# A change to a kernel

A Trainium2 kernel in raw Bass. Each change is traced through the code before it is run; then its result is given, and at the end why.

## The inputs

The reference program's inputs, by name, type and shape:

~~~text
x: float32 [64, 32, 512]
ctx_768: float32 [64, 257, 384]
L0_xattn_Wq: float32 [512, 1024]
L0_xattn_Wk: float32 [384, 1024]
L0_xattn_Wv: float32 [384, 1024]
L0_xattn_Wo: float32 [1024, 512]
L0_xattn_bo: float32 [512]
L0_attn_Wq: float32 [512, 1024]
L0_attn_Wk: float32 [512, 1024]
L0_attn_Wv: float32 [512, 1024]
L0_attn_Wo: float32 [1024, 512]
L0_attn_rel_bias_emb: float32 [32, 16]
L0_ffn_clip_x: float32 [1]
L0_ffn_clip_down: float32 [1]
L0_ffn_w_gate: float32 [1408, 512]
L0_ffn_w_up: float32 [1408, 512]
L0_ffn_w_down: float32 [512, 1408]
~~~

## The kernel

This version passes the check below. Parts that the changes do not touch are left out, as marked.

~~~python
from contextlib import ExitStack
import concourse.bass as bass
import numpy as np
from concourse import mybir
ALU = mybir.AluOpType
ACT = mybir.ActivationFunctionType
F32 = mybir.dt.float32
F32R = mybir.dt.float32r
BF16 = mybir.dt.bfloat16
I32 = mybir.dt.int32
AX_X = mybir.AxisListType.X
P = 128
EPS = 1e-5
RSQRT_SEED = 0x5F3759DF
ROUND = 1.5 * 2.0 ** 23
BUCKETS = 32
class Places:
    def __init__(self, nc, at):
        self.nc, self.at, self.end, self.where = nc, at, nc.sbuf_usable_end, {}
    def __call__(self, name, shape, dtype):
        size = int(np.prod(shape[1:])) * mybir.dt.size(dtype)
        self.where[name] = self.at
        t = self.nc.alloc_sbuf_tensor_at(name, shape, dtype, offset=self.at)
        self.at += -(-size // 32) * 32
        assert self.at <= self.end, (name, self.at, self.end)
        return t
def project_units():
    u = [(("XT", 0, i), ("s0", "s1", "t0", "t1")[i]) for i in range(4)]
    u += [(("WK", 0, c), ("q0", "q1", "o1")[c]) for c in range(3)]
    for s in range(4):
        u += [(("Q", s, j), ("o0", "o1")[j % 2]) for j in range(2)]
        u.append((("Q", s, 2), "o0"))
        if s == 0:
            u += [(("WK", 1, c), ("s0", "s1", "t0")[c]) for c in range(3)] + [(("RT",), "t1")]
        u.append((("Q", s, 3), "o1"))
        for gp in range(2):
            if gp:
                u += [(("Q", s, j), ("o0", "o1")[j % 2]) for j in range(4, 8)]
                if s < 3:
                    u += [(("XT", s + 1, i), ("s0", "s1", "t0", "t1")[i]) for i in range(4)]
                else:
                    u += [(("CT", "start", c), ("t0", "t1")[c]) for c in range(2)]
            for h4 in range(4):
                u += [(("QK", s, 4 * gp + h4, c, par), (("q0", "q1"), ("s0", "s1"), ("t0", "t1"))[c][par])
                      for c in range(3) for par in range(2)]
# ... lines 46 to 51 left out
def cross_units(section):
    u = []
    for b in range(4):
        u += [(("S", b, rg), ("s0", "s1", "q0", "q1")[rg]) for rg in range(4)]
# ... lines 56 to 68 left out
def split_only(units):
    return [u for u in units if u[0][0] in ("XT", "Q", "WK", "CT", "PT", "W")]
def split_only2(units):
    return [u for u in units if u[0][0] in ("XT", "A2")]
def bucket_one_hot(queries, keys, copies, together):
    hot = np.zeros((together, BUCKETS, keys // together, copies * queries), np.float32)
    half, exact = BUCKETS // 2, BUCKETS // 4
    for q in range(queries):
        for k in range(keys):
            far = abs(k - q)
            n = far
            if far >= exact:
                n = exact
                while n < half - 1 and far * far >= exact * exact << (n + 1 - exact):
                    n += 1
            hot[k % together, n + half * (k > q), k // together, q::queries] = 1.0
    return hot.reshape(together * BUCKETS, keys // together, copies * queries)
CHUNK_AT = (2, 4, 6, 7)
def self_units(group_chunks):
    u = [(("XT", 0, i), ("s0", "s1", "t0", "t1")[i]) for i in range(4)]
    u += [(("Q", 0, 0), "q0"), (("BIAS",), "t0")]
    chunk = 0
    for s in range(4):
# ... lines 92 to 105 stand in the diff
            if i == 0:
                u.append((("V2", s, 2, 0), "q0"))
            if i == 1:
                u.append((("V2", s, 3, 0), "q0"))
            if i == 2 and s < 3:
                u += [(("XT", s + 1, k), ("t1", "q0", "q1", "o0")[k]) for k in range(4)]
            if i == 3 and s < 3:
                u.append((("Q", s + 1, 0), "q0"))
            u.append((("WO2", s, i), "t0"))
            if i == 0:
                u.append((("V2", s, 2, 1), "q1"))
            if i == 1:
                u.append((("V2", s, 3, 1), "q1"))
    return u
def x_units():
    return [(("XQ", 0), "q0"), (("XQ", 1), "q1")]
def gate_up_units(last=False):
    u = [((w, i), (("s0", "s1", "t0"), ("o0", "o1", "t1"))[w == "U"][i % 3]) for i in range(11) for w in "GU"]
    return u + (x_units() if not last else [])
def down_units():
    u = []
    for n in range(4):
        u += [(("DN", n, m), (("q0", "q1", "t0", "t1"), ("s0", "s1", "o0", "o1"))[n % 2][m]) for m in range(4)]
# ... lines 129 to 136 left out
def build_kernel(nc, x, ctx_768, Wq, Wk, Wv, Wo, bo, a_Wq, a_Wk, a_Wv, a_Wo, rel_emb, clip_x, clip_down,
                 w_gate, w_up, w_down, out):
    NB, SQ, D = x.shape
    SK, DC = ctx_768.shape[1:]
    INNER = Wq.shape[1]
    HEADS, DH = 16, 64
    assert INNER == HEADS * DH and SQ == 32 and SK == 2 * P + 1
    TOK = NB * SQ
# ... lines 145 to 152 left out
    hot_dram = nc.inline_tensor(bucket_one_hot(SQ, SQ, P // SQ, P // BUCKETS), name="bucket_one_hot").ap()
# ... lines 154 to 158 left out
    with ctx:
        def sem(name):
            return ctx.enter_context(nc.semaphore(name))
        BANKS = ["s0", "s1", "t0", "t1", "o0", "o1", "q0", "q1"]
# ... lines 163 to 182 left out
        PHASES = sb.at
        GROUP = 4
        GROUPS = TILES // GROUP
        WIDE = GROUP * P
        HB = 4 * KC * SQ
        raw = sb("raw", [P, 4, 4, HB], F32)
        wq_raw = nc.alloc_sbuf_tensor_at("wq_raw", [P, KD, INNER], F32, offset=PHASES)
        MIXED = sb.at
        qk = sb("qk", [P, 2, 4, KC, 4, P], F32R)
        HEADWORK = sb.at
        probs = [sb(f"probs{i}", [P, 4, SKP], F32) for i in range(2)]
        pT = sb("pT", [P, 2, 2, 512], F32R)
        cT1_at = sb.at
        cT1 = sb("cT1", [P, 2, KC, SKP], F32R)
        c_nat1 = sb("c_nat1", [P, 2, 2, DC], F32R)
        oT = sb("oT", [P, KC, HEADS, 4, SQ], F32)
# ... lines 199 to 206 left out
        assert early.at <= HEADWORK
        wkT = early("wkT", [P, 2, KI, DC], F32R)
        qT = early("qT", [P, 2, KI, GROUP, P], F32R)
        STAGED = early.at
        assert sb.at <= STAGED
# ... lines 212 to 218 left out
        wo_raw = nc.alloc_sbuf_tensor_at("wo_raw", [P, KI, D], F32, offset=sb.at)
# ... lines 220 to 223 left out
        assert sb.at >= early.where["x_in"]
        cT0_at = sb.at
        cT0 = sb("cT0", [P, 2, KC, SKP], F32R)
        c_nat0 = sb("c_nat0", [P, 2, 2, DC], F32R)
        assert sb.at >= early.where["x_nrm4"]
        sb.at = max(sb.at, early.at)
# ... lines 230 to 235 left out
        qk_dram = nc.dram_tensor("qk_by_tile", [TILES, P, 4, 4, HB], F32, kind="Internal").ap()
# ... lines 237 to 239 left out
        def low_part(name, shape):
            w2_raw[name] = nc.alloc_sbuf_tensor_at(f"w2{name}_raw", shape, F32, offset=sb.at)
# ... lines 242 to 250 left out
        q2 = [sb(f"q2_{i}", [P, GROUP, P], F32) for i in range(2)]
        k2 = [sb(f"k2_{i}", [P, GROUP, P], F32) for i in range(2)]
        pr2 = sb("pr2", [P, GROUP, HEADS, SQ], F32)
        pT2 = [sb(f"pT2_{i}", [P, HEADS, SQ], F32) for i in range(2)]
        sb.at += 2 * HEADS * SQ * 4
        v2 = [sb(f"v2_{i}", [P, INNER], F32) for i in range(2)]
        spare = Places(nc, sb.where["v2_1"])
        w_stage = nc.alloc_sbuf_tensor_at("w_stage", [P, 2, D], F32, offset=spare.at)
        wd_stage = spare("wd_stage", [P, HID], F32)
        w_nat = nc.alloc_sbuf_tensor_at("w_nat", [P, 2, D], BF16, offset=spare.at)
# ... lines 261 to 263 left out
        assert spare.at <= sb.at
        bias = sb("bias", [P, HEADS, SQ], F32)
        x_res2 = sb("x_res2", [P, D], F32)
        assert sb.at == CT0_AT
# ... lines 268 to 276 left out
        chosen = nc.alloc_sbuf_tensor_at("chosen", [P, SQ // KPB, P], F32, offset=CT1_AT)
        emb = nc.alloc_sbuf_tensor_at("emb", [P, KPB * HEADS], F32, offset=CT1_AT + P * SQ // KPB * 4)
# ... lines 279 to 293 left out
        assert sb.at <= CT0_AT + 2 * WIDE * KD * 4 and KD == NCH
# ... lines 295 to 297 left out
        assert spare.at <= sb.where["row"]
# ... lines 299 to 308 left out
        WQ_PARTS = (slice(0, 256), slice(256, 512), slice(512, 1024))
# ... lines 310 to 384 left out
        class Stage:
            def __init__(self, start, sections):
                self.sections, self.end = {}, dict(start)
                for name, units, t0, turns in sections:
                    places, per = numbered(units)[0], total((units, 1))
                    at = {b: self.end[b] - per[b] * t0 for b in BANKS}
                    self.sections[name] = (places, per, at)
                    self.end = {b: self.end[b] + per[b] * turns for b in BANKS}
            def __call__(self, unit, t=0, section="first"):
                places, _, _ = self.sections[section]
                b, n = places[unit]
                return b, self.before(b, t, section, n)
            def before(self, b, t, section, n=0):
                _, per, at = self.sections[section]
                return per[b] * t + (at[b] + n)
# ... lines 400 to 416 left out
        def empty(pe, place):
            b, n = place
            pe.wait_ge(drained[b], n + 1)
            return bank[b], filled[b]
        def full(eng, place):
            b, n = place
            eng.wait_ge(filled[b], n + 1)
            return bank[b], drained[b]
        def taken(eng, place):
            b, n = place
            eng.wait_ge(drained[b], n + 2)
# ... lines 428 to 430 left out
        def pe_group_x(pe, s):
            for i in range(GROUP):
                pe.wait_ge(s_xp, GROUP * s + i + 1)
                ps, done = empty(pe, project(("XT", s, i)))
# ... lines 435 to 437 left out
        def pe_group_q(pe, s, j):
            if j == 0:
                for i in range(GROUP):
                    taken(pe, project(("XT", s, i)))
            if s == 0 and j in (2, 4):
                pe.wait_ge(s_wqlo, j // 2 + 1)
            ps, done = empty(pe, project(("Q", s, j)))
# ... lines 445 to 449 left out
        def pe_first_q(pe):
            for i in range(GROUP):
                pe.wait_ge(copied[project(("XT", 0, i))[0]], SPLIT1(("XT", 0, i), 0, "project")[1] + 1)
            ps, done = empty(pe, project(("Q", 0, 0)))
            for part, moving in ((0, 0), (1, 0), (0, 1)):
                if part:
                    pe.wait_ge(s_wqlo, 1)
                if moving:
                    for i in range(GROUP):
                        taken(pe, project(("XT", 0, i)))
# ... lines 460 to 463 left out
        def pe_group_qk(pe, s, j):
            taken(pe, project(("Q", s, j)))
            if (s, j) == (0, 0):
                for r in range(2):
                    for c in range(KC):
                        taken(pe, project(("WK", r, c)))
            for c in range(KC):
                places = [empty(pe, project(("QK", s, j, c, par))) for par in range(2)]
                for part, moving in PARTS:
                    for par in range(2):
                        r = slice(64 * par, 64 * par + 64)
                        m = pe.matmul(places[par][0][:], wkT[r, part, j, c * P:(c + 1) * P], qT[r, moving, j, :, :],
                                      start=(part, moving) == (0, 0), stop=part == 1)
                        if part == 1:
                            m.then_inc(places[par][1], 1)
        def pe_start_weights(pe, r):
            pe.wait_ge(s_wk[r], 16)
            for c in range(KC):
                ps, done = empty(pe, project(("WK", r, c)))
# ... lines 483 to 488 left out
            ps, done = empty(pe, project(("RT",)))
# ... lines 490 to 516 left out
        def pe_ctxT_chunk(pe, place, keys, c):
            ps, done = empty(pe, place)
# ... lines 519 to 526 left out
        def wait_chunk(pe, t, b, section, c):
            if b:
                taken(pe, U1(("CT", b - 1, c), t, section))
# ... lines 530 to 532 left out
        def pe_scores(pe, t, b, rg, section):
# ... lines 534 to 537 left out
            ps, done = empty(pe, U1(("S", b, rg), t, section))
# ... lines 539 to 546 left out
        def pe_probsT(pe, t, b, section):
            pe.wait_ge(s_scaled, 8 * t + 2 * b)
            pe.wait_ge(s_normed, 8 * t + 2 * b)
            for k in range(2):
                ps, done = empty(pe, U1(("PT", b, k), t, section))
# ... lines 552 to 554 left out
        def pe_pv(pe, t, b, m, section):
            if m == 0:
                for k in range(2):
                    taken(pe, U1(("PT", b, k), t, section))
                pe.wait_ge(s_nat, 4 * t + b)
            ps, done = empty(pe, U1(("PV", b, m), t, section))
# ... lines 561 to 565 left out
        def pe_wv(pe, t, n, section):
            if n == 0:
                pe.wait_ge(s_wvo, 32)
                for m in range(KC):
                    taken(pe, U1(("PV", 0, m), t, section))
            ps, done = empty(pe, U1(("W", n), t, section))
            for h4 in range(4):
                for c in range(KC):
                    for par in range(2):
                        head, slot = 8 * n + 2 * h4 + par, (2 * n + par) * 4 + h4
                        i = pe.matmul(ps[64 * par:64 * par + 64, h4 * P:(h4 + 1) * P],
                                      wv[:, c, head * DH:(head + 1) * DH], oT[:, c, slot, :, :],
                                      start=c == 0, stop=c == KC - 1)
            i.then_inc(done, 1)
        def pe_wo(pe, t, section):
            pe.wait_ge(s_wolo, 4)
            for n in range(2):
                taken(pe, U1(("W", n), t, section))
            ps, done = empty(pe, U1(("WO",), t, section))
# ... lines 585 to 632 left out
        def act_high(act, place, out, in_):
            ps, _ = full(act, place)
# ... lines 635 to 643 left out
        def act_group_q(act, s, j):
            ps, _ = full(act, project(("Q", s, j)))
            nc.scalar.activation(flat(qT[:, 0, j, :, :]), ps[:], ACT.Copy,
                                 scale=QSCALE).then_inc(copied[project(("Q", s, j))[0]], 1)
        def act_group_qk(act, s, j):
            wait_slot(act, s, j)
            for c in range(KC):
                ps, free = full(act, project(("QK", s, j, c, 0)))
                nc.scalar.activation(staged[:, j % 4, :, 0, c * P:(c + 1) * P], tokens_of(ps), ACT.Copy).then_inc(free, 1)
# ... lines 653 to 656 left out
        def act_start_weights(act, r):
# ... lines 658 to 660 left out
            if r:
                ps, free = full(act, project(("RT",)))
                nc.scalar.activation(flat(rem_all[:]), ps[:, 0:KC * NB], ACT.Copy).then_inc(free, 1)
        def act_qk_high(act, t, rg):
            act.wait_ge(s_qraw, 16 * t + 16)
            nc.scalar.activation(qk[:, 0, rg, :, :, :].rearrange("p c b (h q) -> p h (c b) q", h=4),
                                 raw[:, :, rg, :].rearrange("p h (a q) -> p h a q", q=SQ), ACT.Copy).then_inc(s_qhi, 1)
        def act_last_scalars(act, t, b, section):
            if section == "first" and b == 0:
                taken(act, project(("RT",)))
            elif b == 0:
                act.wait_ge(drained["o1"], U1.before("o1", t, section, 1))
            elif section != "first" or b > 1:
                taken(act, U1(("PV", b - 1, 2), t, section))
# ... lines 675 to 717 left out
        def act_cross_tile(act, t, section):
            begun, more = section != "first", section != "last"
            def exp(b, rg):
                bk, _ = U1(("S", b, rg), t, section)
                act.wait_ge(s_max, 16 * t + (4 * b + rg + 1))
                nc.scalar.activation(probs[b % 2][:, rg, 0:SK], bank[bk][:, 0:SK], ACT.Exp, bias=nmax[:, rg:rg + 1],
# ... lines 724 to 813 left out
        def pool_first_self_norm(pool):
            G = nc.gpsimd
# ... lines 816 to 818 left out
            G.tensor_scalar(wide, var, EPS, None, ALU.add).then_inc(s_root, 1)
# ... lines 820 to 834 left out
        def rsqrt_of(ch, stats, ln, tiles):
# ... lines 836 to 839 left out
            ch.step(V.tensor_tensor(mean, stat(1), stat(4), ALU.add))
            ch.step(V.tensor_tensor(spread, stat(1), stat(4), ALU.subtract))
            ch.link(V.tensor_tensor(var, stat(2), stat(5), ALU.add))
            ch.step(V.tensor_scalar(mean, mean, 0.5, None, ALU.mult))
            ch.link(V.scalar_tensor_tensor(spread, spread, 0.25, spread, ALU.mult, ALU.mult))
            ch.link(V.scalar_tensor_tensor(var, var, 1.0 / D, spread, ALU.mult, ALU.add))
            ch.link(V.tensor_scalar(var, var, EPS, None, ALU.add))
            ch.step(V.tensor_scalar(half, var, 0.5, None, ALU.mult))
            ch.link(V.tensor_scalar(r.bitcast(I32), var.bitcast(I32), -0.5, float(RSQRT_SEED), ALU.mult, ALU.add))
            for _ in range(3):
                ch.link(V.tensor_tensor(y, r, r, ALU.mult))
                ch.link(V.scalar_tensor_tensor(y, y, -1.0, half, ALU.mult, ALU.mult))
                ch.link(V.scalar_tensor_tensor(r, y, 1.5, r, ALU.add, ALU.mult))
        def dve_group_rsqrt(dve, s):
            ch = Chain(dve, steps_before(s) + GROUP, s_lnp)
            rsqrt_of(ch, group_stats, group_ln, slice(0, GROUP))
# ... lines 856 to 864 left out
        def dve_group_q(dve, s, j):
            bk, _ = project(("Q", s, j))
            dve.wait_ge(copied[bk], SPLIT1(("Q", s, j), 0, "project")[1] + 1)
            nc.vector.scalar_tensor_tensor(flat(qT[:, 1, j, :, :]), bank[bk][:], QSCALE, flat(qT[:, 0, j, :, :]).bitcast(F32),
                                           ALU.mult, ALU.subtract).then_inc(drained[bk], 1)
        def dve_group_qk(dve, s, j):
            wait_slot(dve, s, j)
            for c in range(KC):
                ps, free = full(dve, project(("QK", s, j, c, 1)))
                nc.vector.tensor_copy(staged[:, j % 4, :, 1, c * P:(c + 1) * P], tokens_of(ps)).then_inc(free, 1)
# ... lines 875 to 883 left out
        def dve_qk_low(dve, t, rg, section=None):
            if section:
                full(dve, U1(("S", 3, rg), t - 1, section))
            dve.wait_ge(s_qhi, 4 * t + (rg + 1))
            part = [qk[:, i, rg, :, :, :].rearrange("p c b (h q) -> p h (c b) q", h=4) for i in range(2)]
            nc.vector.tensor_tensor(part[1], raw[:, :, rg, :].rearrange("p h (a q) -> p h a q", q=SQ), part[0].bitcast(F32),
                                    ALU.subtract).then_inc(s_qlo, 1)
        def dve_project_all(dve):
# ... lines 892 to 900 left out
            for s in range(GROUPS):
# ... lines 902 to 911 left out
                for j in range(4, 8):
# ... lines 913 to 915 left out
                    if s < GROUPS - 1 and j == 5:
                        for i in range(GROUP):
                            full(dve, project(("XT", s, i)))
# ... lines 919 to 939 left out
        def dve_wv(dve, t, n, section):
            part = slice(4 * n, 4 * n + 4)
            dve_cross_low(dve, ("W", n), t, section, flat(aT_low[:, part, :]), flat(aT_high[:, part, :]), 512)
        def dve_attended(dve, t, b, m, section):
            if m == 0:
                dve.wait_ge(s_last, 4 * t + b)
            ps, free = full(dve, U1(("PV", b, m), t, section))
            nc.vector.tensor_scalar(oT[:, m, :, (b - 1) % 4, :], ps[:].rearrange("p (s q) -> p s q", q=SQ),
                                    c_last[:, (b - 1) % 2, m:m + 1], None, ALU.add).then_inc(free, 1)
        def dve_x_out(dve, t, section):
            ps, free = full(dve, U1(("WO",), t, section))
            dve.wait_ge(s_xb, t)
            dve.wait_ge(s_out, 16 * t)
            nc.vector.tensor_tensor(x_out[:], ps[:], x_res[:], ALU.add).then_inc(free, 1)
        def dve_cross_tile(dve, t, section):
            begun, more = section != "first", section != "last"
            def row_max(b, rg):
                ps, _ = full(dve, U1(("S", b, rg), t, section))
                nc.vector.tensor_reduce(nmax[:, rg:rg + 1], ps[:, 0:SK], AX_X, ALU.max, negate=True).then_inc(s_max, 1)
            def inverse(b, rg):
                taken(dve, U1(("S", b, rg), t, section))
# ... lines 961 to 986 left out
            for b in range(0 if begun else 1, 4):
# ... lines 988 to 1036 left out
                if not more and b == 1:
                    dve_first_self_stats(dve, slice(0, 2))
                if not more and b == 2:
                    dve_first_self_stats(dve, slice(2, 4))
# ... lines 1041 to 1052 left out
        def pool_less_last(pool, t, b):
            i = b % 2
            pool.wait_ge(s_ctx[i], 64 * t + 32 * (b // 2 + 1))
            row_ = last_row[i][:].rearrange("p (a d) -> p a d", a=1).to_broadcast([P, 2, DC])
            nc.gpsimd.tensor_tensor(c_raw[i][:], c_raw[i][:], row_, ALU.subtract).then_inc(s_sub, 1)
        def pool_split(pool, t, b, section):
            i = b % 2
            if b > 1 or (b == 1 and section != "first"):
                full(pool, U1(("PV", b - 1, 2), t, section))
            elif b == 1:
                full(pool, project(("QK", GROUPS - 1, 7, KC - 1, 1)))
            elif section == "first":
                full(pool, project(("XT", GROUPS - 1, GROUP - 1)))
# ... lines 1066 to 1068 left out
            G = nc.gpsimd
            G.tensor_tensor(flat(c_nat[i][:, 0, :, :]), flat(c_raw[i][:]), zero.to_broadcast([P, 2 * DC]),
                            ALU.add).then_inc(s_chi, 1)
# ... lines 1072 to 1074 left out
        def pool_bias(pool, t):
            pool.wait_ge(s_wvo, 32)
            pool.wait_ge(s_xres, 16 * t)
            nc.gpsimd.tensor_tensor(x_res[:], x_res[:], bo_all[:], ALU.add).then_inc(s_xb, 1)
        def pool_qk_low(pool, t, rg):
            pool.wait_ge(s_qhi, 4 * t + (rg + 1))
            part = [qk[:, i, rg, :, :, :].rearrange("p c b (h q) -> p h (c b) q", h=4) for i in range(2)]
            nc.gpsimd.tensor_tensor(part[1], raw[:, :, rg, :].rearrange("p h (a q) -> p h a q", q=SQ),
# ... lines 1083 to 1104 left out
        def load_ctx(sp, batch, ahead):
# ... lines 1106 to 1108 left out
            last = keys[:, 2 * P:SK, :].rearrange("a k d -> (a k) d").to_broadcast([P, DC])
# ... lines 1110 to 1116 left out
        def sp_project_all(sp):
# ... lines 1118 to 1123 left out
            def load_wk(r):
                half = slice(512 * r, 512 * r + 512)
# ... lines 1126 to 1132 left out
            for i, clip in enumerate((clip_x, clip_down)):
                sp.dma_start(clips[:, i:i + 1], clip.rearrange("(a n) -> a n", a=1).to_broadcast([P, 1])).then_inc(s_clip, 16)
# ... lines 1135 to 1138 left out
            for s in range(GROUPS):
# ... lines 1140 to 1144 left out
                for j in range(8):
                    for c in range(KC):
                        for par in range(2):
                            taken(sp, project(("QK", s, j, c, par)))
                    pair = qk_dram[GROUP * s:GROUP * (s + 1), :, j % 4, 2 * (j // 4):2 * (j // 4) + 2, :]
                    sp.dma_start(pair.rearrange("t p r n -> p t (r n)"),
                                 staged[:, j % 4, :, :, :].rearrange("p t r n -> p t (r n)")).then_inc(s_staged[j % 4], 16)
                    if (s, j) == (GROUPS - 1, 4):
                        full(sp, project(("CT", "start", 2)))
# ... lines 1154 to 1161 left out
            full(sp, U1(("CT", 0, 2), 0, "first"))
# ... lines 1163 to 1166 left out
            sp.dma_start(bo_all[:], bo.rearrange("(a n) -> a n", a=1).to_broadcast([P, D])).then_inc(s_wvo, 16)
# ... lines 1168 to 1171 left out
        def sp_cross_tile(sp, t, section):
# ... lines 1173 to 1185 left out
            if not more:
                taken(sp, U1(("S", 3, 3), t, section))
# ... lines 1188 to 1191 left out
        def sp_x1(sp, t, section):
            taken(sp, U1(("WO",), t, section))
# ... lines 1194 to 1204 left out
        def own(unit):
            return U2(unit, 0, "self")
        def pe_self_x(pe, s, tiles=range(GROUP)):
            for i in tiles:
                pe.wait_ge(s_xp, GROUP * (GROUPS + s) + i + 1)
                ps, done = empty(pe, own(("XT", s, i)))
                for k in range(KD):
                    m = pe.transpose(ps[:, k * P:(k + 1) * P], x_in2[:, i, k * P:(k + 1) * P], ident[:])
                m.then_inc(done, 1)
        def pe_wide(pe, unit, w, j):
            ps, done = empty(pe, own(unit))
            for k in range(KD):
                for part, moving in PARTS:
                    m = pe.matmul(ps[:], (w2_high[w], w2_low[w])[part][:, k, j * P:(j + 1) * P], xnT2[:, moving, k, :, :],
                                  start=(k, part, moving) == (0, 0, 0), stop=(k, part) == (KD - 1, 1))
            m.then_inc(done, 1)
        def pe_self_q(pe, s, j):
            if j == 0:
                for i in range(GROUP):
                    taken(pe, own(("XT", s, i)))
            if (s, j) == (0, 0):
                pe.wait_ge(s_wlow, 2)
            pe_wide(pe, ("Q", s, j), "q", j)
        def pe_self_k(pe, s, j):
# ... lines 1229 to 1247 stand in the diff
            ps, done = empty(pe, own(("V2", s, i, n)))
            w = (w2_high["v"], w2_low["v"])
            for k in range(KD):
                for part, moving in PARTS:
                    m = pe.matmul(ps[:], xnT2[:, part, k, i, :], w[moving][:, k, 512 * n:512 * (n + 1)],
                                  start=(k, part, moving) == (0, 0, 0), stop=(k, part) == (KD - 1, 1))
            m.then_inc(done, 1)
        def pe_self_attended(pe, s, i):
            pe.wait_ge(s_pd, GROUP * s + i + 1)
            for n in range(2):
                taken(pe, own(("V2", s, i, n)))
            places = [empty(pe, own(("A2", s, i, b))) for b in range(4)]
            for head in range(HEADS):
                d, j = slice(64 * (head % 2), 64 * (head % 2) + 64), head // 2
                for b in range(4):
                    r = slice(SQ * b, SQ * b + SQ)
                    m = pe.matmul(places[b][0][d, j * SQ:(j + 1) * SQ], v2[i % 2][r, head * DH:(head + 1) * DH],
                                  pT2[i % 2][r, head, :], start=True, stop=True)
                    if head == HEADS - 1:
                        m.then_inc(places[b][1], 1)
        def pe_self_out(pe, s, i):
            if (s, i) == (0, 0):
                pe.wait_ge(s_wlow, 8)
            ps, done = empty(pe, own(("WO2", s, i)))
            w = (w2_high["o"], w2_low["o"])
            for b in range(4):
                taken(pe, own(("A2", s, i, b)))
# ... lines 1275 to 1279 left out
        def pe_turn_weights(pe, c):
            pe.wait_ge(s_wround, c + 1)
            if c >= FC:
                for part, chunks in enumerate((range(8), range(8, FC))):
                    ps, done = empty(pe, own(("DT", c - FC, part)))
                    for k in chunks:
                        m = pe.transpose(bf16_blocks(ps, 2 * D)[:, k % 8, :], wd_nat[:, k * P:(k + 1) * P], ident16[:])
                    m.then_inc(done, 1)
                return
            ps, done = empty(pe, own(("GUT", c)))
            for w in range(2):
                for k in range(KD):
                    m = pe.transpose(bf16_blocks(ps, 2 * D)[:, KD * w + k, :], w_nat[:, w, k * P:(k + 1) * P], ident16[:])
            m.then_inc(done, 1)
        def chunk_at(s, j):
            if j in CHUNK_AT and CHUNK_AT.index(j) < CHUNKS[s]:
                return sum(CHUNKS[:s]) + CHUNK_AT.index(j)
            return None
        def pe_self_all(pe):
            pe.wait_ge(s_id16, 1)
            pe.wait_ge(s_emb, 16 * (KPB + 1))
            ps, done = empty(pe, own(("BIAS",)))
            for k in range(SQ // KPB):
                n = KPB * HEADS
                m = pe.matmul(ps[:, k * n:(k + 1) * n], chosen[:, k, :], emb[:], start=True, stop=True)
            m.then_inc(done, 1)
            for s in range(GROUPS):
# ... lines 1307 to 1318 stand in the diff
                for i in range(GROUP):
                    pe_self_attended(pe, s, i)
                    if i < 2:
                        pe_self_v(pe, s, i + 2, 0)
                    if i == 2 and s < GROUPS - 1:
                        pe_self_x(pe, s + 1)
                    if i == 3 and s < GROUPS - 1:
                        pe_self_q(pe, s + 1, 0)
                    pe_self_out(pe, s, i)
                    if i < 2:
                        pe_self_v(pe, s, i + 2, 1)
        def act_copy(act, place, out):
            ps, free = full(act, place)
            nc.scalar.activation(out, ps[:], ACT.Copy).then_inc(free, 1)
        def act_self_x(act, s):
# ... lines 1334 to 1339 stand in the diff
        def act_self_v(act, s, i, n):
            act_copy(act, own(("V2", s, i, n)), v2[i % 2][:, 512 * n:512 * (n + 1)])
        def head_pairs(ps):
            return ps[:, 0:KI * SQ].rearrange("p (j q) -> p j q", q=SQ)
        def act_self_attended(act, s, i):
            for b in range(4):
                act_high(act, own(("A2", s, i, b)), aT2[:, 0, :, SQ * b:SQ * b + SQ], head_pairs)
        def act_exp(act, s, i):
            act.wait_ge(s_shift, GROUP * s + i + 1)
            nc.scalar.activation(pr2[:, i, :, :], pr2[:, i, :, :], ACT.Exp).then_inc(s_exp, 1)
        def act_round_weights(act, c):
            if c > FC:
                for part in range(2):
                    full(act, own(("DT", c - FC - 1, part)))
            elif c:
                full(act, own(("GUT", c - 1)))
            if c < FC:
                act.wait_ge(s_wclamp, 2 * c + 2)
                nc.scalar.activation(w_nat[:], w_stage[:], ACT.Copy, bias=-ROUND).then_inc(s_wround, 1)
            else:
                act.wait_ge(s_dclamp, c - FC + 1)
                nc.scalar.activation(wd_nat[:], wd_stage[:], ACT.Copy, bias=-ROUND).then_inc(s_wround, 1)
        def halves(ap):
# ... lines 1363 to 1368 left out
        def act_self_all(act):
            ps, free = full(act, own(("BIAS",)))
            nc.scalar.activation(bias[:].rearrange("p h k -> p k h"), ps[:].rearrange("p (k h) -> p k h", h=HEADS),
                                 ACT.Copy).then_inc(free, 1)
# ... lines 1373 to 1384 left out
                act_self_v(act, s, 0, 1)
                act_exp(act, s, 0)
                act.wait_ge(s_wgu, 16 * sum(CHUNKS[:s + 1]))
                act_self_v(act, s, 1, 0)
                act_exp(act, s, 1)
                act_self_v(act, s, 1, 1)
                act_self_attended(act, s, 0)
                act_exp(act, s, 2)
                act_self_v(act, s, 2, 0)
                act_self_v(act, s, 2, 1)
                act_exp(act, s, 3)
                act_self_attended(act, s, 1)
                act_self_v(act, s, 3, 0)
                act_self_v(act, s, 3, 1)
                act_self_attended(act, s, 2)
                if s < GROUPS - 1:
                    act_self_x(act, s + 1)
                act_self_attended(act, s, 3)
                if s < GROUPS - 1:
                    act_self_q(act, s + 1, 0)
        def own_low(dve, unit, out, high, in_):
            dve_low(dve, own(unit), SPLIT2(unit, 0, "self"), out, high, in_)
        def dve_self_x(dve, s, tiles=range(GROUP)):
# ... lines 1408 to 1426 stand in the diff
                            ALU.subtract).then_inc(s_shift, 1)
        def dve_self_probs(dve, s, i, ch):
            V = nc.vector
            dve.wait_ge(s_exp, GROUP * s + i + 1)
            ch.link(V.tensor_reduce(sum2[:], pr2[:, i, :, :], AX_X, ALU.add))
            ch.link(V.reciprocal(sum2[:], sum2[:]))
            ch.link(V.tensor_tensor(pr2[:, i, :, :], pr2[:, i, :, :],
                                    sum2[:].rearrange("p (h a) -> p h a", a=1).to_broadcast([P, HEADS, SQ]), ALU.mult))
            if s or i > 1:
                for b in range(4):
                    full(dve, own(("A2",) + ((s, i - 2) if i > 1 else (s - 1, i + 2)) + (b,)))
            V.transpose(pT2[i % 2][:], pr2[:, i, :, :]).then_inc(s_pd, 1)
        def dve_self_attended(dve, s, i):
            for b in range(4):
                q = slice(SQ * b, SQ * b + SQ)
                own_low(dve, ("A2", s, i, b), aT2[:, 1, :, q], aT2[:, 0, :, q], head_pairs)
        def dve_self_out(dve, s, i, ch2):
            V = nc.vector
            t = GROUP * s + i
            ps, free = full(dve, own(("WO2", s, i)))
            dve.wait_ge(s_xres, 16 * t + 16 * (TILES + 1))
            if t == 0:
                dve.wait_ge(s_out, 16 * (TILES + 1))
            if s and i == 0:
                dve.wait_ge(s_x3st, 16 * s)
            V.tensor_tensor(x_out4[:, i, :], ps[:], x_res2[:], ALU.add).then_inc(free, 1)
            taken(dve, own(("WO2", s, i)))
# ... lines 1454 to 1457 left out
        def dve_short_rsqrt(dve, i, ch2):
# ... lines 1459 to 1463 left out
            ch2.link(V.tensor_scalar(y, last_stats[:, 1:2], EPS, None, ALU.add))
            ch2.step(V.tensor_scalar(negative, y, -0.5, None, ALU.mult))
            ch2.link(V.tensor_scalar(r.bitcast(I32), y.bitcast(I32), -0.5, float(RSQRT_SEED), ALU.mult, ALU.add))
            for _ in range(3):
                ch2.link(V.scalar_tensor_tensor(y, r, negative, r, ALU.mult, ALU.mult))
                ch2.link(V.scalar_tensor_tensor(r, y, 1.5, r, ALU.add, ALU.mult))
# ... lines 1470 to 1484 left out
        def clamp(data, inverse, out, link):
            V = nc.vector
            link(V.tensor_scalar(data, data, inverse, 127.0, ALU.mult, ALU.min))
            return V.tensor_scalar(out, data, -128.0, ROUND, ALU.max, ALU.add)
# ... lines 1489 to 1505 left out
                                    None, ALU.mult))
            ch.link(V.reciprocal(wrow[:, 4:6], wrow[:, 2:4]))
            for w in range(2):
                clamp(w_stage[:, w, :], wrow[:, 4 + w:5 + w], w_stage[:, w, :], ch.link).then_inc(s_wclamp, 1)
        def bf16_blocks(ps, width):
            return ps[:].bitcast(BF16)[:, 0:width].rearrange("p (k n) -> p k n", n=P)
        def dve_turned(dve, c):
            if c:
                dve.wait_ge(s_wgu, 16 * c)
            units = [("GUT", c)] if c < FC else [("DT", c - FC, part) for part in range(2)]
            for part, unit in enumerate(units):
                ps, free = full(dve, own(unit))
                k = FC - 8 if part else 8
                nc.vector.tensor_scalar(w_turned[:, 8 * part:8 * part + k, :], bf16_blocks(ps, 2 * D)[:, 0:k, :], 1.0, None,
                                        ALU.mult).then_inc(free, 1)
        def dve_weight(dve, name):
            for h in range(2):
                raw_, high, low = (halves(a)[h] for a in (w2_raw[name], w2_high[name], w2_low[name]))
                dve.wait_ge(s_whigh, 2 * "qkvo".index(name) + h + 1)
                nc.vector.tensor_tensor(low, raw_, high.bitcast(F32), ALU.subtract).then_inc(s_wlow, 1)
        def dve_self_all(dve):
            ch, ch2 = Chain(dve, 0, s_dve), Chain(dve, 0, s_ln2)
# ... lines 1528 to 1535 stand in the diff
                    if j in (3, 5, 7) and chunk_at(s, j - 1) is not None:
                        dve_turned(dve, chunk_at(s, j - 1))
                    if j < 7 and chunk_at(s, j + 1) is not None:
                        dve_gate_up_weights(dve, chunk_at(s, j + 1), ch)
                    if j == 3 and more:
                        dve_group_stats(dve, GROUPS + s + 1, x_in2)
                    if j == 4 and s == 0:
                        dve_weight(dve, "v")
                    if j == 5 and more:
                        dve_group_rsqrt(dve, GROUPS + s + 1)
                    if j == 7 and more:
                        dve_group_norm(dve, GROUPS + s + 1, x_in2, x_in2)
                    if j == 6 and s == 0:
# ... lines 1549 to 1555 stand in the diff
                dve_self_max(dve, s, 2, ch)
                dve.wait_ge(s_wgu, 16 * sum(CHUNKS[:s + 1]))
                dve_self_attended(dve, s, 0)
                dve_self_probs(dve, s, 1, ch)
                dve_self_max(dve, s, 3, ch)
                dve_self_out(dve, s, 0, ch2)
                dve_self_attended(dve, s, 1)
                dve_self_probs(dve, s, 2, ch)
                dve_self_out(dve, s, 1, ch2)
                if not more:
                    dve_out_rsqrt(dve, slice(0, 2), ch2)
                dve_self_attended(dve, s, 2)
                if more:
                    dve_self_x(dve, s + 1)
                dve_self_probs(dve, s, 3, ch)
                dve_self_out(dve, s, 2, ch2)
                dve_self_attended(dve, s, 3)
                if not more:
                    dve_out_norm(dve, s, slice(0, 2), ch2)
                    dve_short_rsqrt(dve, 2, ch2)
                    dve_out_norm(dve, s, slice(2, 3), ch2)
                dve_self_out(dve, s, 3, ch2)
                if not more:
                    dve_short_rsqrt(dve, 3, ch2)
                    dve_out_norm(dve, s, slice(3, 4), ch2)
# ... lines 1581 to 1589 left out
        def store_turned(sp, c):
            if c < FC:
                taken(sp, own(("GUT", c)))
                sp.dma_start(wgu_dram[c], w_turned[:, 0:2 * KD, :].rearrange("p k n -> p (k n)")).then_inc(s_wgu, 16)
            else:
                for part in range(2):
                    taken(sp, own(("DT", c - FC, part)))
                sp.dma_start(wd_dram[c - FC], w_turned[:].rearrange("p k n -> p (k n)")).then_inc(s_wgu, 16)
        def sp_self_all(sp):
            load_chunk(sp, 0)
            full(sp, own(("BIAS",)))
            load_w2(sp, "v")
            load_w2(sp, "o")
            for s in range(GROUPS):
                more = s < GROUPS - 1
                if more:
                    for i in range(GROUP):
                        full(sp, own(("XT", s, i)))
# ... lines 1608 to 1620 left out
                for i in range(GROUP):
                    t = GROUP * s + i
                    taken(sp, own(("WO2", s, i)))
# ... lines 1624 to 1638 left out
        def tokens(half):
            return slice(2 * half, 2 * half + 2)
        def pe_x(pe, half, n, section, turn):
            pe.wait_ge(s_xround, 2 * turn + (half + 1))
            ps, done = empty(pe, U3(("XQ", half), n, section))
# ... lines 1644 to 1648 left out
        def pe_gate_up(pe, n, section):
            for b in ("q0", "q1"):
                pe.wait_ge(drained[b], U3.before(b, n, section, 1))
            for i in range(FC):
                for w in range(2):
                    ps, done = empty(pe, U3(("GU"[w], i), n, section))
# ... lines 1655 to 1660 left out
        def pe_ffn(pe):
            pe.wait_ge(s_wide, 1)
            ps, done = empty(pe, U3(("ROW",), 0, "first"))
# ... lines 1664 to 1672 left out
            for n in range(NCH):
                banks = [empty(pe, U3(("DN", n, m), 0, "down")) for m in range(4)]
# ... lines 1675 to 1690 left out
            for half in range(2):
                ps, done = empty(pe, U3(("DN", NCH - 1, 3 + half), 0, "down"))
# ... lines 1693 to 1696 left out
        def act_x_scale(act, half, turn):
# ... lines 1698 to 1700 left out
            nc.scalar.activation(x_stage[:, tokens(half), :], later[:, bass.ds(4 * turn, 2), :], ACT.Copy,
                                 scale=tiny[:, 7:8], bias=ROUND).then_inc(s_xscaled, 1)
        def act_x_round(act, half, turn):
            act.wait_ge(s_xclamp, 2 * turn + (half - 1))
            nc.scalar.activation(xq_nat[:, tokens(half), :], x_stage[:, tokens(half), :], ACT.Copy,
                                 bias=-ROUND).then_inc(s_xround, 1)
        def act_x_take(act, half, n, section, turn):
            ps, free = full(act, U3(("XQ", half), n, section))
# ... lines 1709 to 1712 left out
            nc.scalar.activation(dst, bf16_blocks(ps, 2 * D).rearrange("p (k t) n -> p k (t n)", t=2),
                                 ACT.Copy).then_inc(free, 1)
        def act_gate_up(act, n, section):
            for i in range(FC):
                empty(act, U3(("U", i), n, section))
                ps, free = full(act, U3(("G", i), n, section))
                nc.scalar.activation(silu[i % 4][:], ps[:], ACT.Silu, scale=gu_scale[:, i:i + 1]).then_inc(free, 1)
# ... lines 1720 to 1726 left out
        def act_ffn(act):
# ... lines 1728 to 1730 left out
            nc.scalar.activation(sd_wide[:], down_scale[:].rearrange("p (c a) -> p c a", a=1).to_broadcast([P, KD, P]),
# ... lines 1732 to 1735 left out
            nc.scalar.activation(x_stage[:, late, :], xn3_all[:, late, :], ACT.Copy, scale=tiny[:, 7:8],
                                 bias=ROUND).then_inc(s_x1, 1)
            act.wait_ge(s_x1, 1)
            nc.scalar.activation(xq_nat[:, late, :], x_stage[:, late, :], ACT.Copy, bias=-ROUND).then_inc(s_x1, 1)
# ... lines 1740 to 1747 left out
            for n in range(NCH):
                for p, (i0, i1) in enumerate(PIECES):
                    if (n, p) != (0, 0):
                        data = h_all[:, n, i0:i1, :]
                        nc.scalar.activation(data, data, ACT.Copy, scale=tiny[:, 11:12], bias=ROUND).then_inc(s_hscaled, 1)
                for p, (i0, i1) in enumerate(PIECES):
                    if on_scalar(n, p):
                        act.wait_ge(s_hscaled, len(PIECES) * n + p)
                        act.wait_ge(s_hround, len(PIECES))
                        nc.scalar.activation(hq[n][:, i0:i1, :], h_all[:, n, i0:i1, :], ACT.Copy,
                                             bias=-ROUND).then_inc(s_hneg, 1)
        def rounded_to_bf16(out, data, link):
            V = nc.vector
            link(V.tensor_scalar(out, data, -ROUND, 127.0, ALU.add, ALU.min))
            return V.tensor_scalar(out, out, -128.0, None, ALU.max)
        def dve_first_x(dve, ch):
            V = nc.vector
            early, late = tokens(0), tokens(1)
            ch.link(V.tensor_scalar(x_stage[:, early, :], xn3_all[:, early, :], tiny[:, 7:8], ROUND, ALU.mult, ALU.add))
# ... lines 1767 to 1769 left out
            ps, free = full(dve, U3(("XQ", 0), 0, "first"))
            V.tensor_copy(xqT[:, :, 0:256], bf16_blocks(ps, 2 * D).rearrange("p (k t) n -> p k (t n)", t=2)).then_inc(free, 1)
        def dve_gate_up(dve, n, section):
# ... lines 1773 to 1775 left out
            def h_max(i, count=2):
                taken(dve, U3(("U", i), n, section))
# ... lines 1778 to 1780 left out
            for i in range(FC):
                if i and section == "last":
                    h_max(i - 1, 1)
                taken(dve, U3(("G", i), n, section))
                ps, free = full(dve, U3(("U", i), n, section))
                V.scalar_tensor_tensor(h_of(i), ps[:], gu_scale[:, FC + i:FC + i + 1], silu[i % 4][:], ALU.mult,
                                       ALU.mult).then_inc(free, 1)
# ... lines 1788 to 1797 left out
        def dve_ffn(dve):
# ... lines 1799 to 1802 left out
            ch.link(V.tensor_scalar(tiny[:, 2:4], tiny[:, 0:2], 1.0, None, ALU.add))
# ... lines 1804 to 1823 left out
            def pieces(c):
                for p, (i0, i1) in enumerate(PIECES):
# ... lines 1826 to 1830 left out
                    if (c, p) == (0, 0):
                        ch.link(V.tensor_scalar(data, data, tiny[:, 11:12], ROUND, ALU.mult, ALU.add))
# ... lines 1833 to 1835 left out
            def scaled(k, m):
                ps, free = full(dve, U3(("DN", k, m), 0, "down"))
                if k >= 2:
                    dve.wait_ge(s_store[k % 2][m], 16)
                V.tensor_tensor(y_sb[k % 2][m][:], ps[:], row[:], ALU.mult).then_inc(free, 1)
            def summed(k, m):
                y = y_sb[k % 2][m]
                taken(dve, U3(("DN", k, m), 0, "down"))
                V.tensor_tensor(y[:], y[:], x2_all[:, 4 * k + m, :], ALU.add).then_inc(s_o, 1)
            pieces(0)
            taken(dve, U3(("ROW",), 0, "first"))
# ... lines 1847 to 1868 left out
            for half in range(2):
                part, place = slice(256 * half, 256 * half + 256), U3(("DN", 3, 3 + half), 0, "down")
                ps, free = full(dve, place)
                if half == 0:
                    dve.wait_ge(s_store[1][3], 16)
                V.tensor_tensor(y[:, part], ps[:, 0:256], row[:, part], ALU.mult).then_inc(free, 1)
                taken(dve, place)
                V.tensor_tensor(y[:, part], y[:, part], x2_all[:, TILES - 1, part], ALU.add).then_inc(s_o, 1)
        def pool_ffn(pool):
            G = nc.gpsimd
# ... lines 1879 to 1882 left out
        def sp_ffn(sp):
# ... lines 1884 to 1891 left out
            for half in range(2):
                part = slice(256 * half, 256 * half + 256)
# ... lines 1894 to 1913 left out
        def _(pool):
            G = nc.gpsimd
# ... lines 1916 to 1923 left out
            full(pool, U1(("S", 3, 3), TILES - 1, "last"))
# ... lines 1925 to 1983 left out
~~~

## The check

Each version is built for the chip and then run in the instruction-level simulator with its race detector on. The run must end, and the outputs must be finite and agree with the reference within bounds. A version can fail by a data race, a semaphore race, a deadlock, NaN or inf, wrong values, a read of memory that it has not written, or a refusal by the build. The simulator fills memory that was never written with NaN and refuses most reads of bytes that still belong to an earlier tile.

## Change 1, to the kernel above

~~~diff
--- before.py
+++ after.py
@@ -92,14 +92,14 @@
         for j in range(8):
             if j:
                 u.append((("Q", s, j), ("q0", "q1")[j % 2]))
-            if j:
-                u += [(("SC", s, j - 1, par), ("s0", "s1")[par]) for par in range(2)]
+            if j and j % 2 == 0:
+                u += [(("SC", s, j // 2 - 1, par), ("s0", "s1")[par]) for par in range(2)]
             u.append((("K", s, j), ("o0", "o1")[j % 2]))
             if j in CHUNK_AT and CHUNK_AT.index(j) < group_chunks[s]:
                 u += [(("GUT", chunk), "t1")] if chunk < 11 else [(("DT", chunk - 11, 0), "t1"), (("DT", chunk - 11, 1), "t0")]
                 chunk += 1
         u.append((("V2", s, 0, 0), "q0"))
-        u += [(("SC", s, 7, par), ("s0", "s1")[par]) for par in range(2)]
+        u += [(("SC", s, 3, par), ("s0", "s1")[par]) for par in range(2)]
         u += [(("V2", s, 0, 1), "q1"), (("V2", s, 1, 0), "q0"), (("V2", s, 1, 1), "q1")]
         for i in range(4):
             u += [(("A2", s, i, b), ("s0", "s1", "o0", "o1")[b]) for b in range(4)]
@@ -1229,19 +1229,22 @@
             if (s, j) == (0, 0):
                 pe.wait_ge(s_wlow, 4)
             pe_wide(pe, ("K", s, j), "k", j)
-        def pe_self_scores(pe, s, j):
-            taken(pe, own(("Q", s, j)))
-            taken(pe, own(("K", s, j)))
-            places = [empty(pe, own(("SC", s, j, par))) for par in range(2)]
-            for i in range(GROUP):
-                for par in range(2):
-                    r = slice(64 * par, 64 * par + 64)
-                    for b in range(4):
-                        rows_ = slice(SQ * b, SQ * b + SQ)
-                        m = pe.matmul(places[par][0][rows_, i * SQ:(i + 1) * SQ], q2[j % 2][r, i, rows_], k2[j % 2][r, i, rows_],
-                                      start=True, stop=True)
-                    if i == GROUP - 1:
-                        m.then_inc(places[par][1], 1)
+        def pe_self_scores(pe, s, pair):
+            places = [empty(pe, own(("SC", s, pair, par))) for par in range(2)]
+            for j in (2 * pair, 2 * pair + 1):
+                if j % 2:
+                    taken(pe, own(("Q", s, j)))
+                    taken(pe, own(("K", s, j)))
+                for i in range(GROUP):
+                    at = (j % 2 * GROUP + i) * SQ
+                    for par in range(2):
+                        r = slice(64 * par, 64 * par + 64)
+                        for b in range(4):
+                            rows_ = slice(SQ * b, SQ * b + SQ)
+                            m = pe.matmul(places[par][0][rows_, at:at + SQ], q2[j % 2][r, i, rows_], k2[j % 2][r, i, rows_],
+                                          start=True, stop=True)
+                        if j % 2 and i == GROUP - 1:
+                            m.then_inc(places[par][1], 1)
         def pe_self_v(pe, s, i, n):
             if (s, i, n) == (0, 0, 0):
                 pe.wait_ge(s_wlow, 6)
@@ -1307,12 +1310,13 @@
                 for j in range(8):
                     if j:
                         pe_self_q(pe, s, j)
-                        pe_self_scores(pe, s, j - 1)
+                    if j and j % 2 == 0:
+                        pe_self_scores(pe, s, j // 2 - 1)
                     pe_self_k(pe, s, j)
                     if chunk_at(s, j) is not None:
                         pe_turn_weights(pe, chunk_at(s, j))
                 pe_self_v(pe, s, 0, 0)
-                pe_self_scores(pe, s, 7)
+                pe_self_scores(pe, s, 3)
                 pe_self_v(pe, s, 0, 1)
                 pe_self_v(pe, s, 1, 0)
                 pe_self_v(pe, s, 1, 1)
@@ -1334,6 +1338,9 @@
             for i in range(GROUP):
                 act_high(act, own(("XT", s, i)), xnT2[:, 0, :, i, :], lambda ps: ps[:].rearrange("p (k n) -> p k n", k=KD))
         def act_self_q(act, s, j):
+            if j and j % 2 == 0:
+                for par in range(2):
+                    full(act, own(("SC", s, j // 2 - 1, par)))
             act_copy(act, own(("Q", s, j)), flat(q2[j % 2][:]))
         def act_self_k(act, s, j):
             act_copy(act, own(("K", s, j)), flat(k2[j % 2][:]))
@@ -1408,19 +1415,22 @@
             for i in tiles:
                 own_low(dve, ("XT", s, i), xnT2[:, 1, :, i, :], xnT2[:, 0, :, i, :],
                         lambda ps: ps[:].rearrange("p (k n) -> p k n", k=KD))
-        def dve_self_scores(dve, s, j):
-            if (s, j) == (0, 0):
+        def dve_self_scores(dve, s, pair):
+            if (s, pair) == (0, 0):
                 taken(dve, own(("BIAS",)))
             for par in range(2):
-                head = 2 * j + par
-                ps, free = full(dve, own(("SC", s, j, par)))
-                nc.vector.tensor_tensor(pr2[:, :, head, :], ps[:, 0:GROUP * SQ].rearrange("p (t k) -> p t k", k=SQ),
-                                        bias[:, head:head + 1, :].to_broadcast([P, GROUP, SQ]), ALU.add).then_inc(free, 1)
+                ps, free = full(dve, own(("SC", s, pair, par)))
+                for j in (2 * pair, 2 * pair + 1):
+                    head = 2 * j + par
+                    scores = ps[:, j % 2 * GROUP * SQ:(j % 2 + 1) * GROUP * SQ].rearrange("p (t k) -> p t k", k=SQ)
+                    added = nc.vector.tensor_tensor(pr2[:, :, head, :], scores,
+                                                    bias[:, head:head + 1, :].to_broadcast([P, GROUP, SQ]), ALU.add)
+                added.then_inc(free, 1)
         def dve_self_max(dve, s, i, ch):
             V = nc.vector
             if i == 0:
                 for par in range(2):
-                    taken(dve, own(("SC", s, 7, par)))
+                    taken(dve, own(("SC", s, 3, par)))
             ch.link(V.tensor_reduce(mx2[:, i, :], pr2[:, i, :, :], AX_X, ALU.max))
             V.tensor_tensor(pr2[:, i, :, :], pr2[:, i, :, :],
                             mx2[:, i, :].rearrange("p (h a) -> p h a", a=1).to_broadcast([P, HEADS, SQ]),
@@ -1528,8 +1538,8 @@
             for s in range(GROUPS):
                 more = s < GROUPS - 1
                 for j in range(8):
-                    if j:
-                        dve_self_scores(dve, s, j - 1)
+                    if j and j % 2 == 0:
+                        dve_self_scores(dve, s, j // 2 - 1)
                     if j == 0 and s:
                         dve_out_rsqrt(dve, slice(0, GROUP), ch2)
                         dve_out_norm(dve, s - 1, slice(0, GROUP), ch2)
@@ -1549,7 +1559,7 @@
                         dve_weight(dve, "o")
                 if chunk_at(s, 7) is not None:
                     dve_turned(dve, chunk_at(s, 7))
-                dve_self_scores(dve, s, 7)
+                dve_self_scores(dve, s, 3)
                 dve_self_max(dve, s, 0, ch)
                 dve_self_max(dve, s, 1, ch)
                 dve_self_probs(dve, s, 0, ch)
~~~

### Trace

1. The hunks in order.
- `self_units`: the SC units go from eight pairs per group to four, `("SC", s, j // 2 - 1, par)` on s0/s1, listed after Q at j = 2, 4, 6. SC 3 comes after V2(s,0,0).
- `pe_self_scores(pe, s, pair)`: two j values go into one bank per par, columns `at:at + SQ`; the `taken` of Q and K is under `if j % 2`; one increment per par and pair.
- `pe_self_all`: calls at j = 2, 4, 6, then pair 3.
- `act_self_q`: at j = 2, 4, 6 it also waits `full` on SC j//2 - 1.
- `dve_self_scores`: two adds per bank into `pr2`, one increment on the last.
- `dve_self_max`: waits for SC 3 instead of SC 7.
- `dve_self_all`: calls at j = 2, 4, 6, then pair 3.

2. Does the unit list agree with the PE order? At j = 2 the list gives Q(s,2) on q0, SC(s,0) on s0/s1, K(s,2) on o0, then GUT (or the DT units, from chunk 11 on). `pe_self_all` issues `pe_self_q`, `pe_self_scores(pe, s, 0)`, `pe_self_k`, `pe_turn_weights`. At the end the list is V2(s,0,0), SC 3, V2(s,0,1), as in the code. Each SC unit has one PE increment (`if j % 2 and i == GROUP - 1`) and one DVE increment (`added.then_inc(free, 1)`). The counts on s0/s1 agree.

3. Do the bank and shapes hold? `at = (j % 2 * GROUP + i) * SQ` gives 0, 32, 64, 96 for even j and 128 to 224 for odd j. The end is 256 fp32, 1 KiB of a 2 KiB bank. DVE reads 0:128 and 128:256, each viewed as [P,4,32], against the bias broadcast of the same shape. Each score is one matmul with `start=True, stop=True`. The Trainium skill's PSUM page says such a start clears the written bits of the bank and quadrant, not the data, so earlier columns survive. Par 0 and par 1 are different row tiles and write different banks, which that page's warning about row tiles asks for. This closes.

4. Are the overwrites of q2 safe? Pair 0 now reads `q2[0]` after PE has issued Q(s,2), whose copy also goes to `q2[0]`. Without a wait ACT could overwrite Q(s,0). The added `full(act, own(("SC", s, j // 2 - 1, par)))` stands before that copy for both pars, and its increment comes from the last odd-j matmuls. The TensorE page says matmuls complete in program order, so the even ones have finished too. Q(s,3) goes to `q2[1]`; its PE unit is issued after the pair 0 scores, so its `filled` implies that they have ended. This closes.

5. Overwrites of k2: K(s,2) goes to `k2[0]` and K(s,3) to `k2[1]`. Both PE units are issued after the pair 0 scores, and `act_copy` waits for their `filled`. The first K of the next group comes after pair 3 on PE. This closes.

6. Who orders the reads of q2 and k2 against the ACT writes? The old code took Q(s,j) and K(s,j) before each j. The new code runs `for j in (2 * pair, 2 * pair + 1)` and takes only `if j % 2`. Pair 0 of group 0 by hand: j = 0 has no `taken`, and its matmuls read `q2[0][r, i, rows_]` and `k2[0][r, i, rows_]`. Then j = 1 takes Q(0,1) on q1 and K(0,1) on o1, after the j = 0 matmuls have been issued.

7. Does some other PE wait cover `q2[0]`? Q(0,2) lies on q0, where the preceding unit is Q(0,0). If Q(0,0) has number n, `empty` for n+1 waits `drained[q0] >= n + 2`, which is exactly `taken` of Q(0,0). `pe_self_q(pe, 0, 2)` stands before the scores, so the q side is covered.

8. Does some other PE wait cover `k2[0]`? The writer is `act_copy(act, own(("K", s, j)), flat(k2[j % 2][:]))`, which increments `drained[o0]`. The next o0 unit is K(0,2), and its `empty` is issued after the pair 0 scores, which is too late. The PE waits between K(0,0) and the even-j matmuls are these:
- Q(0,1): `empty` on q1, whose previous unit predates K(0,0).
- K(0,1): `empty` on o1, whose previous unit also predates K(0,0).
- Q(0,2): `empty` on q0, met by the copy of Q(0,0).
- SC(0,0): `empty` on s0 and s1, previous uses XT(0,0) and XT(0,1).

The `s_wlow` waits in `pe_self_q` and `pe_self_k` are for (0,0) only and stand before K(0,0)'s matmuls. The first chunk in `CHUNK_AT` is at j = 2, and `pe_turn_weights` comes after the scores there. None of these waits needs the ACT copy of K(0,0).

9. Could the q0 wait imply the K(0,0) copy through ACT order? It is met by the copy of Q(0,0). The ACT body of the j loop is left out. The printed end of the preceding group puts `act_self_q(act, s + 1, 0)` before the next group's K copies, so for s >= 1 the wait is met by an instruction ahead of K(s,0) on ACT. An earlier completion says nothing about a later one. The `taken` of K(s,1) would imply it, but it stands after the matmuls in question.

10. Does it recur? In group 1, o1 last held A2(0,3,3) and s0/s1 held A2(0,3,0) and A2(0,3,1); all are drained before K(1,0) matters. Pair 0 is again without cover. For a middle trip, pair 1 reads `k2[0]` of K(s,2); a GUT chunk there waits on `s_wround`, which could cover it depending on the unprinted ACT order. The last pair reads `k2[0]` of K(s,6), whose drain is asked for only by the later A2 on o0. Pair 0 needs none of these.

11. Deadlock: ACT waits for SC 0 before copying Q(s,2). PE needs only Q(s,1) and K(s,1) for SC 0, and their units precede Q(s,2) on PE. Filling Q(s,2) on q0 needs only Q(s,0) drained. DVE frees SC 0 at its j = 2, before SC 1 is filled. The printed lines show no cycle; the place of `act_round_weights` is unprinted.

12. DVE neighbours: the even-j add has no increment and the odd-j add that follows carries it. They write different heads of `pr2` and only read the bank. `dve_self_max` waits for the last odd add of SC 3 on both pars. The SBUF/PSUM rules allow one PSUM input beside the SBUF bias. The Trainium skill calls the VectorE queue strict FIFO, so this is a weaker concern than step 8.

13. Weighing: numbering, bank space, the q2 reuse and the DVE side hold up. The fault met first is PE reading `k2[0]` in pair 0 with no semaphore path from the ACT write of K(s,0). It is unordered whatever the timing; the four intervening Q and K steps may make the values right in practice, but a race detector should still find the pair. A data race on `k2_0` is the forecast.

Verdict before the run: it fails with a data race (chance of passing: 8 in 100).

### Result

The version failed with a data race.

~~~text
RaceCondition: Single-core race (core 0)
READ(k2_0_112) without proper synchronization with prior op WRITE(k2_0_112) which is Activation instruction #1033, but this READ is only synchronized with Activation instructions through #1031.
Prior Instruction I-9952 : ACT Activation wait:S[filled_o0]>=129 out=[dt.float32@k2_0_112_set:[[512, 128], [1, 512]]] in=[dt.float32@psum_o0_set:[[512, 128], [1, 512]], 0, 1, 0] func=ActivationFunctionType.Copy  update:S[drained_o0]++1
Current Instruction I-4345 :  PE Matmult wait:S[drained_s1]>=103 out=[dt.float32@psum_s0_set:[[512, 32], [1, 32]]] in=[dt.float32@k2_0_112_set:[[512, 64], [1, 32]], dt.float32@q2_0_110_set:[[512, 64], [1, 32]]] start_tensor_calc=True stop_tensor_calc=True tile_size=(64, 32) tile_position=(0, 0) 
~~~

## Trying a fix

Step 8 found this. The matmul reading `k2_0_112` has passed `drained_s1 >= 103` but is covered only through Activation #1031; the K copy into `k2_0_112`, woken by `filled_o0 >= 129`, is #1033. The even-j takes removed by `if j % 2:` must return, for every pair.

~~~diff
--- before.py
+++ after.py
@@ -1233,7 +1233,6 @@
             places = [empty(pe, own(("SC", s, pair, par))) for par in range(2)]
             for j in (2 * pair, 2 * pair + 1):
-                if j % 2:
-                    taken(pe, own(("Q", s, j)))
-                    taken(pe, own(("K", s, j)))
+                taken(pe, own(("Q", s, j)))
+                taken(pe, own(("K", s, j)))
                 for i in range(GROUP):
                     at = (j % 2 * GROUP + i) * SQ
~~~

Both copies of each j now stand before that j's matmuls, in all four pairs. No increment or place changes. The even K copy needs only its own filled bank and comes before the SC wait in `act_self_q`, so no cycle shows in printed lines. The main risk is in left-out code: a reuse that leaned on the former odd-j score waits, or the place of the chunk rounding, could show a second fault. That risk looks small. Chance of passing: 87 in 100.

The patched version passed the check.

The run confirms that the race is gone and that the new takes close no cycle; the patched version was not run on a chip. The patch cures the fault and gives up only the start of even matmuls before their own K copy. The even Q take is redundant: the `empty` on q0 before each pair's scores already asks for it. "comes before the SC wait in `act_self_q`" was a guess at the left-out ACT loop.

## Why change 1 failed

Each matmul that reads `q2` or `k2` needs an earlier PE wait that covers the ACT copy that filled it. Before the change, `pe_self_scores` took Q and K of its own `j` ahead of every group of matmuls. By the skill, engines run in parallel and synchronize only through semaphores, so a chip could also read stale k data, though the intervening work may often hide it (not run).

The trace in hindsight. Step 8 decided it, and its list of waits holds. Step 13 is false where it says "the four intervening Q and K steps": between K(s,0) and the pair 0 matmuls PE issues three, Q(s,1), K(s,1) and Q(s,2). Steps 9 and 10 leaned on the left-out ACT body for group 0 and for the chunk waits. The message settles that ACT order gave no cover for the reported read; it does not name the pair, which is likely pair 0 of group 0. The patched version keeps the numbering, the bank packing, the wait in `act_self_q` and the DVE adds, so the doubts closed in steps 2 to 5, 11 and 12 stay closed for the check.

To carry over. When a change batches two steps and keeps the waits only for the second, list the operands the first step reads and find, for each, a wait issued before it that cannot pass until the writer has finished, through the writer's own increment or one that is ordered after the writer. Here a bank-reuse wait covered q2 but none covered k2.
